# A change to a kernel

A Trainium2 kernel in Tile for eight cores. Each change is traced through the code before it is run; then its result is given, and at the end why.

## The inputs

From the reference program:

~~~python
kernel_name = 'mk_adj_preln_d2_adj_512_3db684'
~~~

The reference program's inputs, by name, type and shape, before any split over the cores:

~~~text
x: bfloat16 [4096, 512]
adj: bfloat16 [4096, 4096]
L0_gnn_W: bfloat16 [8, 512, 64]
L0_gnn_a_origin: bfloat16 [8, 64]
L0_gnn_a_dst: bfloat16 [8, 64]
L1_gnn_Wks: bfloat16 [8, 512, 64]
L1_gnn_Wqs: bfloat16 [8, 512, 64]
L1_gnn_Wvs: bfloat16 [8, 512, 64]
L1_gnn_Wo: bfloat16 [8, 64, 512]
~~~

## The kernel

This version passes the check below.

~~~python
from contextlib import ExitStack
import concourse.bass as bass
from concourse import mybir
from concourse.masks import make_identity
from concourse.replica_groups import CoreAddress, get_dma_mask_from_physical, logical_to_physical_core_id
BF = mybir.dt.bfloat16
F32 = mybir.dt.float32
U32 = mybir.dt.uint32
I32 = mybir.dt.int32
ALU = mybir.AluOpType
ACT = mybir.ActivationFunctionType
AX = mybir.AxisListType
ENG = mybir.EngineType
GROUPS = [list(range(8))]
ROUND = 12582912.0
NT = 4
START = ((0, 4, 6), (0, 4, 6), (0, 0, 6), (0, 0, 5))
NS = (9, 9, 8, 8)
OFF = (0, NS[0], NS[0] + NS[1], NS[0] + NS[1] + NS[2])
NSUM = sum(NS)
PARTS = ((0, 16), (16, 24), (24, 32))
AW = 130
KVW = 512 + 8 * 65
def input_shard_spec():
    return {}
def kernel(tc, ins, outs):
    nc = tc.nc
    x, adj, out = ins["x"], ins["adj"], outs[0]
    W0, a_dst = ins["L0_gnn_W"], ins["L0_gnn_a_dst"]
    Wk, Wq, Wv, Wo = (ins["L1_gnn_" + n] for n in ("Wks", "Wqs", "Wvs", "Wo"))
    pid = nc.sync.partition_id()
    adjTd = [nc.dram_tensor(f"adjTd{t}", [4097, AW], BF) for t in range(NT)]
    kvd = nc.dram_tensor("kvd", [4097, KVW], BF)
    outd = nc.dram_tensor("outd", [NT - 1, 8, 128, 512], BF)
    outl = nc.dram_tensor("outl", [2, 8, 128, 256], BF)
    nc.scalar.preload_act_table_set("natural_log_exp_and_others")
    with tc.sbuf_pool(name="keep", bufs=1) as kp, tc.sbuf_pool(name="work", bufs=2) as wp, \
            tc.psum_pool(name="ps", bufs=2) as pp, tc.manual_schedule(engines={ENG.SP, ENG.Pool}), ExitStack() as ctx:
        xt = kp.tile([128, NT, 512], BF, name="xt")
        nc.sync.dma_start(out=xt[:], in_=x[:].rearrange("(k t c) f -> c k t f", t=NT, c=8)[bass.ds(pid, 1)])
        ab = kp.tile([128, 8, 64], BF, name="ab")
        nc.scalar.dma_start(out=ab[:], in_=a_dst[:].rearrange('h d -> (h d)').unsqueeze(0).to_broadcast([128, 512]))
        w0 = kp.tile([128, 8, 4, 64], BF, name="w0")
        nc.sync.dma_start(out=w0[:], in_=W0[:].rearrange("h (p k) d -> p h k d", k=4))
        zrow = kp.tile([1, KVW], BF, name="zrow")
        nc.vector.memset(zrow[:], 0.0)
        nc.sync.dma_start(out=kvd[0:1, :], in_=zrow[:])
        for t in range(NT):
            nc.scalar.dma_start(out=adjTd[t][0:1, :], in_=zrow[:, 0:AW])
        ident = kp.tile([128, AW], BF, name="ident")
        nc.vector.memset(ident[:, 128:AW], 1.0)
        make_identity(nc, ident[:, 0:128])
        idn = ident[:, 0:128]
        eps = kp.tile([128, 1], F32, name="eps")
        nc.vector.memset(eps[:], 1e-5)
        early = tc.sbuf_pool(name="early", bufs=1)
        ep = early.__enter__()
        adjn = ep.tile([128, NT, 4096], BF, name="adjn")
        av = adj[:].rearrange("(k t c) j -> c k t j", t=NT, c=8)
        for t in range(NT):
            nc.sync.dma_start(out=adjn[:, t, :], in_=av[bass.ds(pid, 1), :, t, :])
        G = kp.tile([128, NT, 520], BF, name="G")
        Gall = [kp.tile([128, 8, 520], BF, name=f"Gall{t}") for t in range(NT)]
        KV = kp.tile([128, NT, KVW], BF, name="KV")
        adjT = kp.tile([128, NT, 32, AW], BF, name="adjT")
        x1 = kp.tile([128, NT, 512], F32, name="x1")
        QT = kp.tile([128, 4, 512], BF, name="QT")
        masks = kp.tile([128, NSUM, AW], BF, name="masks")
        idx_m = kp.tile([128, NSUM], I32, name="idx_m")
        idx_kv = kp.tile([128, NSUM], I32, name="idx_kv")
        tri = ep.tile([128, 128], BF, name="tri")
        nc.gpsimd.memset(tri[:], 1.0)
        nc.gpsimd.affine_select(out=tri[:], in_=tri[:], pattern=[[1, 128]], compare_op=ALU.is_gt, fill=0.0, base=0, channel_multiplier=-1)
        slots = ep.tile([128, max(NS)], BF, name="slots")
        nc.gpsimd.iota(slots[:], pattern=[[1, max(NS)]], base=0, channel_multiplier=0, allow_small_or_imprecise_dtypes=True)
        iok = ep.tile([128, 1], F32, name="iok")
        nc.gpsimd.iota(iok[:], pattern=[[0, 1]], base=0, channel_multiplier=1, allow_small_or_imprecise_dtypes=True)
        ikt = ep.tile([128, 32], BF, name="ikt")
        nc.gpsimd.iota(ikt[:], pattern=[[1, 32]], base=1, channel_multiplier=0, allow_small_or_imprecise_dtypes=True)
        onesm = ep.tile([128, 128], BF, name="onesm")
        nc.gpsimd.memset(onesm[:], 1.0)
        ioa = ep.tile([128, 128, 32], BF, name="ioa")
        nc.gpsimd.iota(ioa[:], pattern=[[1, 128], [0, 32]], base=0, channel_multiplier=0, allow_small_or_imprecise_dtypes=True)
        onesf = ep.tile([128, 32], F32, name="onesf")
        nc.gpsimd.memset(onesf[:], 1.0)
        nc.gpsimd.memset(KV[:, :, 512:].rearrange("p t (h e) -> p t h e", e=65)[:, :, :, 64:65], 1.0)
        cc_cm = tc.collective(
            replica_groups=GROUPS,
            shared_outs=[g[:] for g in Gall] + [kvd[:], outd[:], outl[:]],
            sems=3 * NT + 1,
        )
        cc = cc_cm.__enter__()
        def ln_stats(srcs):
            n = len(srcs)
            mv = wp.tile([128, n, 2], F32, name="mv")
            for i, s in enumerate(srcs):
                st = wp.tile([128, 6], F32, name="st")
                nc.vector.bn_stats(out=st[:], in_=s)
                nc.vector.bn_aggr(out=mv[:, i, :], in_=st[:])
            rs = wp.tile([128, n, 2], F32, name="rs")
            nc.scalar.activation(rs[:, :, 0], mv[:, :, 1], ACT.Ln, bias=eps[:])
            nc.scalar.activation(rs[:, :, 0], rs[:, :, 0], ACT.Exp, scale=-0.5)
            nc.vector.scalar_tensor_tensor(out=rs[:, :, 1], in0=mv[:, :, 0], scalar=-1.0, in1=rs[:, :, 0], op0=ALU.mult, op1=ALU.mult)
            return rs
        def norm_T(src, rs, hT):
            hn = wp.tile([128, 512], BF, name="hn")
            nc.vector.tensor_scalar(out=hn[:], in0=src, scalar1=rs[:, 0:1], scalar2=rs[:, 1:2], op0=ALU.mult, op1=ALU.add)
            pt = pp.tile([128, 4, 128], BF, name="pt", tag="tr")
            hv = hn[:].rearrange("q (i k) -> q k i", k=4)
            for k in range(4):
                nc.tensor.transpose(pt[:, k, :], hv[:, k, :], idn)
            nc.scalar.activation(hT, pt[:], ACT.Relu)
        rs0 = ln_stats([xt[:, t, :] for t in range(NT)])
        wtmp = wp.tile([128, 8, 4, 64], BF, name="wtmp", bufs=1)
        nc.vector.tensor_tensor(out=wtmp[:], in0=w0[:], in1=ab[:].unsqueeze(2).to_broadcast([128, 8, 4, 64]), op=ALU.mult)
        wa = kp.tile([128, 4, 8], BF, name="wa")
        waf = wp.tile([128, 8, 4], F32, name="waf", bufs=1)
        nc.vector.tensor_reduce(out=waf[:], in_=wtmp[:], op=ALU.add, axis=AX.X)
        nc.vector.tensor_copy(wa[:], waf[:].rearrange("p h k -> p k h"))
        for t in range(NT):
            hT0 = wp.tile([128, 4, 128], BF, name="hT0")
            norm_T(xt[:, t, :], rs0[:, t, :], hT0[:])
            pt8 = pp.tile([128, 1, 8], F32, name="pt8", tag="tr")
            for k in range(4):
                nc.tensor.matmul(pt8[:, 0, 0:8], hT0[:, k, :], wa[:, k, :], start=(k == 0), stop=(k == 3))
            pm = pp.tile([128, 8, 64], F32, name="pm", tag="tr")
            for k in range(4):
                nc.tensor.matmul(pm[:], hT0[:, k, :], w0[:, :, k, :], start=(k == 0), stop=(k == 3))
            nc.scalar.activation(G[:, t, 512:520], pt8[:, 0, 0:8], ACT.Exp)
            nc.vector.tensor_tensor(
                out=G[:, t, 0:512].rearrange("p (h d) -> p h d", h=8), in0=pm[:],
                in1=G[:, t, 512:520].unsqueeze(2).to_broadcast([128, 8, 64]), op=ALU.mult)
            n = cc.remote_dma_broadcast_einops(Gall[t][:], G[:, t, :], remote_sem=cc.sems[t], repeat="R p f -> S p R f")
            cc.wait_inc(cc.sems[t], n, acquire=[Gall[t][:]])
        wk = kp.tile([128, 8, 4, 64], BF, name="wk")
        wqp = kp.tile([128, 4, 8, 64], BF, name="wqp")
        wv = kp.tile([128, 8, 4, 64], BF, name="wv")
        wo = kp.tile([128, 4, 512], BF, name="wo")
        weights = (
            (wk, Wk[:].rearrange("h (p k) d -> p h k d", k=4)), (wv, Wv[:].rearrange("h (p k) d -> p h k d", k=4)),
            (wqp, Wq[:].rearrange("h (p k) d -> p k h d", k=4)), (wo, Wo[:].rearrange("(p two) d o -> (two d) p o", two=2)))
        a4 = adjn[:].rearrange("q t (k kt) -> q t kt k", kt=32)
        EVAC = ("sv", "sv", "ssv", "s")
        lists = [dict() for _ in range(NT)]
        def transpose_adj(t, g0=0, g1=6):
            for g in range(g0, g1):
                k0 = 6 * g
                nk = min(6, 32 - k0)
                spare = t < 2 and g % 3 == 2
                pt = pp.tile([128, 2, 512], F32, name="pta", tag="acc2" if spare else "s", bufs=1 if spare else 2)
                for u in range(nk):
                    nc.tensor.matmul(pt[:, u // 3, (u % 3) * AW:(u % 3 + 1) * AW], a4[:, t, k0 + u, :], ident[:], start=True, stop=True)
                if nk == 6:
                    src = pt[:, :, 0:3 * AW]
                    dst = adjT[:, t, k0:k0 + 6, :].rearrange("p (b u) q -> p b (u q)", b=2)
                else:
                    src = pt[:, 0, 0:nk * AW]
                    dst = adjT[:, t, k0:k0 + nk, :].rearrange("p u q -> p (u q)")
                e = EVAC[t][g % len(EVAC[t])]
                if e == "s":
                    nc.scalar.copy(dst, src)
                else:
                    (nc.vector if e == "v" else nc.gpsimd).tensor_copy(dst, src)
        def store_adj(t):
            nc.sync.dma_start(out=adjTd[t][1:, :].rearrange("(k kt) q -> k kt q", kt=32), in_=adjT[:, t, :, :])
        def load_weight(n):
            nc.sync.dma_start(out=weights[n][0][:], in_=weights[n][1])
        def list_counts(t):
            L = lists[t]
            fl = L["fl"] = ep.tile([128, 32], F32, name="fl", bufs=2)
            nc.vector.tensor_scalar(out=fl[:], in0=adjT[:, t, :, 128], scalar1=1.0, scalar2=None, op0=ALU.min)
            inc = L["inc"] = ep.tile([128, 32], F32, name="inc", bufs=2)
            tot = ep.tile([128, 3], BF, name="tot", bufs=2)
            for u, (a, b) in enumerate(PARTS):
                nc.vector.tensor_tensor_scan(out=inc[:, a:b], data0=onesf[:, a:b], data1=fl[:, a:b], initial=0.0, op0=ALU.mult, op1=ALU.add)
                nc.vector.tensor_copy(tot[:, u:u + 1], inc[:, b - 1:b])
            pb = pp.tile([128, 6], F32, name="pb", tag="tr")
            nc.tensor.matmul(pb[:, 0:3], tri[:], tot[:], start=True, stop=True)
            nc.tensor.matmul(pb[:, 3:6], onesm[:], tot[:], start=True, stop=True)
            base = L["base"] = ep.tile([128, 6], F32, name="base", bufs=2)
            nc.vector.tensor_copy(base[:], pb[:])
            for u in range(2):
                nc.vector.tensor_scalar(out=base[:, 3 + u:4 + u], in0=base[:, 3 + u:4 + u], scalar1=128.0 * START[t][u + 1], scalar2=None, op0=ALU.max)
                nc.vector.tensor_tensor(out=base[:, u + 1:u + 2], in0=base[:, u + 1:u + 2], in1=base[:, 3 + u:4 + u], op=ALU.add)
                nc.vector.tensor_tensor(out=base[:, 4 + u:5 + u], in0=base[:, 4 + u:5 + u], in1=base[:, 3 + u:4 + u], op=ALU.add)
        def list_slots(t):
            L = lists[t]
            fl, inc, base = L["fl"], L["inc"], L["base"]
            pos = ep.tile([128, 32], F32, name="pos", bufs=2)
            for u, (a, b) in enumerate(PARTS):
                nc.vector.scalar_tensor_tensor(out=pos[:, a:b], in0=inc[:, a:b], scalar=base[:, u:u + 1], in1=fl[:, a:b], op0=ALU.add, op1=ALU.mult)
            nc.vector.tensor_scalar(out=pos[:], in0=pos[:], scalar1=-1.0, scalar2=None, op0=ALU.add)
            hi = ep.tile([128, 32], F32, name="hi", bufs=2)
            nc.vector.tensor_scalar(out=hi[:], in0=pos[:], scalar1=-63.75, scalar2=1.0 / 128, op0=ALU.add, op1=ALU.mult)
            nc.vector.tensor_scalar(out=hi[:], in0=hi[:], scalar1=ROUND, scalar2=-ROUND, op0=ALU.add, op1=ALU.add)
            lo = ep.tile([128, 32], BF, name="lo", bufs=2)
            nc.vector.scalar_tensor_tensor(out=lo[:], in0=hi[:], scalar=-128.0, in1=pos[:], op0=ALU.mult, op1=ALU.add)
            hib = ep.tile([128, 32], BF, name="hib", bufs=2)
            nc.vector.tensor_copy(hib[:], hi[:])
            ns = NS[t]
            oneh = ep.tile([128, 32, max(NS)], BF, name="oneh", bufs=2)
            nc.vector.tensor_tensor(out=oneh[:, :, 0:ns], in0=hib[:].unsqueeze(2).to_broadcast([128, 32, ns]),
                                    in1=slots[:, 0:ns].unsqueeze(1).to_broadcast([128, 32, ns]), op=ALU.is_equal)
            rhs = L["rhs"] = ep.tile([128, 32, 2, max(NS)], BF, name="rhs", bufs=2)
            nc.vector.tensor_scalar(out=rhs[:, :, 0, 0:ns], in0=oneh[:, :, 0:ns], scalar1=iok[:], scalar2=None, op0=ALU.mult)
            nc.vector.tensor_tensor(out=rhs[:, :, 1, 0:ns], in0=oneh[:, :, 0:ns], in1=ikt[:].unsqueeze(2).to_broadcast([128, 32, ns]), op=ALU.mult)
            oh = L["oh"] = ep.tile([128, 128, 32], BF, name="oh", bufs=2)
            nc.vector.tensor_tensor(out=oh[:], in0=lo[:].unsqueeze(1).to_broadcast([128, 128, 32]), in1=ioa[:], op=ALU.is_equal)
        def list_keys(t):
            ns, oh, rhs = NS[t], lists[t]["oh"], lists[t]["rhs"]
            pl = pp.tile([128, 2, max(NS)], F32, name="pl", tag="tr")
            for kt in range(32):
                nc.tensor.matmul(pl[:, :, 0:ns], oh[:, :, kt], rhs[:, kt, :, 0:ns], start=(kt == 0), stop=(kt == 31))
            li = ep.tile([128, max(NS)], F32, name="li", bufs=2)
            nc.vector.tensor_copy(li[:, 0:ns], pl[:, 1, 0:ns])
            c = slice(OFF[t], OFF[t] + ns)
            nc.vector.scalar_tensor_tensor(out=idx_m[:, c], in0=pl[:, 0, 0:ns], scalar=32.0, in1=li[:, 0:ns], op0=ALU.mult, op1=ALU.add)
            nc.vector.scalar_tensor_tensor(out=li[:, 0:ns], in0=li[:, 0:ns], scalar=128.0, in1=pl[:, 0, 0:ns], op0=ALU.mult, op1=ALU.add)
            nc.vector.tensor_scalar(out=idx_kv[:, c], in0=li[:, 0:ns], scalar1=-127.0, scalar2=0.0, op0=ALU.add, op1=ALU.max)
        def gather_masks(t):
            for c in range(NS[t]):
                i = OFF[t] + c
                nc.gpsimd.indirect_dma_start(
                    out=masks[:, i, :], out_offset=None, in_=adjTd[t][:],
                    in_offset=bass.IndirectOffsetOnAxis(ap=idx_m[:, i:i + 1].bitcast(U32), axis=0))
        accs, hTs = {}, {}
        def aggregate(t, k0, k1):
            if k0 == 0:
                accs[t] = pp.tile([128, 2, 512], F32, name="acc", tag="s" if t % 2 else "acc2", bufs=2 if t % 2 else 1)
            for kt in range(k0, k1):
                l = adjT[:, t, kt, 0:128]
                g = Gall[kt // 8]
                nc.tensor.matmul(accs[t][:, 0, :], l, g[:, kt % 8, 0:512], start=(kt == 0), stop=(kt == 31))
                nc.tensor.matmul(accs[t][:, 1, 0:8], l, g[:, kt % 8, 512:520], start=(kt == 0), stop=(kt == 31))
        def residual(t):
            acc = accs.pop(t)
            rd = wp.tile([128, 8], F32, name="rd")
            nc.vector.reciprocal(rd[:], acc[:, 1, 0:8])
            x1t = x1[:, t, :]
            nc.vector.tensor_tensor(out=x1t.rearrange("p (h d) -> p h d", h=8), in0=acc[:, 0, :].rearrange("p (h d) -> p h d", h=8),
                                    in1=rd[:].unsqueeze(2).to_broadcast([128, 8, 64]), op=ALU.mult)
            nc.vector.tensor_tensor(out=x1t, in0=x1t, in1=xt[:, t, :], op=ALU.add)
            return ln_stats([x1t])
        def normed(t, rs):
            hTs[t] = wp.tile([128, 4, 128], BF, name="hT")
            norm_T(x1[:, t, :], rs[:, 0, :], hTs[t][:])
        def project_qkv(t):
            hT = hTs.pop(t)
            pkv = pp.tile([128, 2, 512], F32, name="pkv", tag="s")
            for u, w in enumerate((wk, wv)):
                for k in range(4):
                    nc.tensor.matmul(pkv[:, u, :], hT[:, k, :], w[:, :, k, :], start=(k == 0), stop=(k == 3))
            nc.scalar.copy(KV[:, t, 0:512], pkv[:, 0, :])
            nc.vector.tensor_copy(KV[:, t, 512:].rearrange("p (h e) -> p h e", e=65)[:, :, 0:64], pkv[:, 1, :].rearrange("p (h d) -> p h d", h=8))
            dst = kvd[1 + 1024 * t:1025 + 1024 * t, :].rearrange("(R p) f -> R p f", R=8)
            n = cc.remote_dma_broadcast_einops(dst, KV[:, t, :], remote_sem=cc.sems[NT + t], repeat="R p f -> S R p f")
            cc.wait_inc(cc.sems[NT + t], n, acquire=[dst])
            pq = pp.tile([128, 4, 128], F32, name="pq", tag="tr")
            for p in range(4):
                for k in range(4):
                    nc.tensor.matmul(pq[:, p, :], wqp[:, k, 2 * p:2 * p + 2, :].rearrange("p h d -> p (h d)"), hT[:, k, :], start=(k == 0), stop=(k == 3))
            nc.scalar.copy(QT[:, :, t * 128:(t + 1) * 128], pq[:])
        order = tc.manual_schedule(engines={ENG.PE})
        order.__enter__()
        transpose_adj(0)
        transpose_adj(1)
        store_adj(1)
        store_adj(0)
        list_counts(0)
        list_slots(0)
        transpose_adj(2)
        store_adj(2)
        for n in range(4):
            load_weight(n)
        list_counts(1)
        transpose_adj(3, 0, 2)
        list_slots(1)
        for g in range(2, 6):
            aggregate(0, 2 * g - 4, 2 * g - 2)
            transpose_adj(3, g, g + 1)
        store_adj(3)
        list_keys(0)
        gather_masks(0)
        list_counts(2)
        aggregate(0, 8, 20)
        list_slots(2)
        list_keys(1)
        gather_masks(1)
        list_counts(3)
        aggregate(0, 20, 32)
        rs = residual(0)
        list_slots(3)
        aggregate(1, 0, 6)
        list_keys(2)
        aggregate(1, 6, 15)
        normed(0, rs)
        aggregate(1, 15, 19)
        project_qkv(0)
        gather_masks(2)
        aggregate(1, 19, 24)
        list_keys(3)
        aggregate(1, 24, 32)
        early.__exit__(None, None, None)
        rs = residual(1)
        aggregate(2, 0, 15)
        normed(1, rs)
        aggregate(2, 15, 19)
        project_qkv(1)
        gather_masks(3)
        aggregate(2, 19, 32)
        outv = out[:].rearrange("(k t r) f -> t r k f", t=NT, r=8)
        def send(cc, t, pieces):
            for arm in tc.SwitchCoreId([ENG.Pool, ENG.SP], n=128):
                lead = arm.logical - arm.logical % 8
                phys = [logical_to_physical_core_id(lead + r, arm.node_id_4) for r in range(8)]
                root = CoreAddress.from_physical(phys[0])
                engines = [get_dma_mask_from_physical(p, phys[0]) for p in phys]
                me = arm.logical % 8
                for Y, dst, sem, _ in pieces:
                    cc.remote_dma(dst[me], Y[:], remote_sem=sem, pid=root.pnc, routing_id=root.rid, dma_engine_mask=engines[me])
                if me == 0:
                    for _, dst, sem, o in pieces:
                        cc.wait_inc(sem, sum(m.bit_count() for m in engines), acquire=[dst])
                        nc.sync.dma_start(out=o, in_=dst)
        seq = [(t, c) for t, c0, c1 in ((0, 0, 4), (1, 0, 6), (0, 4, 9), (1, 6, 9), (2, 0, 8), (3, 0, 8)) for c in range(c0, c1)]
        N = len(seq)
        AHEAD = 11
        ap_ = ctx.enter_context(tc.sbuf_pool(name="att", bufs=3))
        gp = ctx.enter_context(tc.sbuf_pool(name="gat", bufs=AHEAD + 5))
        ends = {max(i for i in range(N) if seq[i][0] == t): t for t in range(NT)}
        kvs, kTs, Pms, avs, os_, Ys, ready = {}, {}, {}, {}, {}, {}, {}
        part = [wp.tile([128, 2, 260], F32, name=f"part{t}", bufs=1) for t in range(2)]
        def slot(i):
            return OFF[seq[i][0]] + seq[i][1]
        def gather(i):
            kvs[i] = gp.tile([128, KVW], BF, name="kv")
            nc.gpsimd.indirect_dma_start(
                out=kvs[i][:], out_offset=None, in_=kvd[0:1 + 128 * PARTS[max(u for u in range(3) if seq[i][1] >= START[seq[i][0]][u])][1], :],
                in_offset=bass.IndirectOffsetOnAxis(ap=idx_kv[:, slot(i):slot(i) + 1].bitcast(U32), axis=0))
        def keys(i):
            pt = pp.tile([128, 4, 128], BF, name="ptk", tag="tr")
            for p in range(4):
                nc.tensor.transpose(pt[:, p, :], kvs[i][:, p * 128:(p + 1) * 128], idn)
            kTs[i] = ap_.tile([128, 4, 128], BF, name="kT")
            nc.vector.tensor_copy(kTs[i][:], pt[:])
        def scores(i):
            t = seq[i][0]
            kT = kTs.pop(i)
            s = pp.tile([128, 2, 4, 128], F32, name="s", tag="s")
            for p in range(4):
                for u in range(2):
                    nc.tensor.matmul(s[:, u, p, :], kT[64 * u:64 * u + 64, p, :], QT[64 * u:64 * u + 64, p, t * 128:(t + 1) * 128], start=True, stop=True)
            P = ap_.tile([128, 8, 128], BF, name="P")
            nc.scalar.activation(P[:], s[:].rearrange("k u p q -> k (u p) q"), ACT.Exp, scale=0.125)
            Pms[i] = ap_.tile([128, 2, 4, 128], BF, name="Pm", bufs=5)
            nc.vector.tensor_tensor(out=Pms[i][:].rearrange("k u p q -> k (u p) q"), in0=P[:],
                                    in1=masks[:, slot(i), 0:128].unsqueeze(1).to_broadcast([128, 8, 128]), op=ALU.mult)
        def first(i):
            return i == 0 or (seq[i - 1][0] != seq[i][0])
        def last(i):
            return i == N - 1 or (seq[i + 1][0] != seq[i][0])
        def values(i):
            t = seq[i][0]
            if first(i):
                avs[t] = pp.tile([128, 2, 512], F32, name="av", tag="acc2", bufs=1)
            accv = avs[t][:, :, 0:260].rearrange("p b (h e) -> p b h e", e=65)
            Pm, kv = Pms.pop(i), kvs.pop(i)
            for h in range(8):
                nc.tensor.matmul(accv[:, h // 4, h % 4, :], Pm[:, h % 2, h // 2, :], kv[:, 512 + 65 * h:577 + 65 * h],
                                 start=(first(i) and h % 4 == 0), stop=last(i), skip_group_check=True)
            if last(i) and i not in ends:
                nc.scalar.copy(part[t][:], avs.pop(t)[:, :, 0:260])
        def norm(t):
            acc = avs.pop(t)
            sums = ap_.tile([128, 2, 260], F32, name="sums", bufs=2)
            if t < 2:
                nc.vector.tensor_tensor(out=sums[:], in0=acc[:, :, 0:260], in1=part[t][:], op=ALU.add)
            else:
                nc.scalar.copy(sums[:], acc[:, :, 0:260])
            sv = sums[:].rearrange("p b (h e) -> p (b h) e", e=65)
            rd = wp.tile([128, 8], F32, name="rd1")
            nc.vector.reciprocal(rd[:], sv[:, :, 64])
            os_[t] = ap_.tile([128, 8, 64], BF, name="o", bufs=2)
            nc.vector.tensor_tensor(out=os_[t][:], in0=sv[:, :, 0:64], in1=rd[:].unsqueeze(2).to_broadcast([128, 8, 64]), op=ALU.mult)
        def finish(t):
            acc = avs.pop(t)
            py = pp.tile([128, 2, 512], F32, name="pyl", tag="s")
            oT = ap_.tile([128, 4, 128], BF, name="oT", bufs=2)
            for u in range(2):
                sv = acc[:, u, 0:260].rearrange("p (h e) -> p h e", e=65)
                rd = wp.tile([128, 4], F32, name="rdl")
                nc.vector.reciprocal(rd[:], sv[:, :, 64])
                o = ap_.tile([128, 4, 64], BF, name="ol", bufs=2)
                nc.vector.tensor_tensor(out=o[:], in0=sv[:, :, 0:64], in1=rd[:].unsqueeze(2).to_broadcast([128, 4, 64]), op=ALU.mult)
                pt = pp.tile([128, 2, 128], BF, name="ptl", tag="tr")
                of = o[:].rearrange("q h d -> q (h d)")
                for p in range(2):
                    nc.tensor.transpose(pt[:, p, :], of[:, p * 128:(p + 1) * 128], idn)
                nc.scalar.copy(oT[:, 2 * u:2 * u + 2, :], pt[:])
            for v in range(2):
                for p in range(4):
                    nc.tensor.matmul(py[:, v, 0:256], oT[:, p, :], wo[:, p, 256 * v:256 * v + 256], start=(p == 0), stop=(p == 3))
                Y = ap_.tile([128, 256], BF, name="Yl", bufs=2)
                nc.vector.tensor_tensor(out=Y[:], in0=py[:, v, 0:256], in1=x1[:, t, 256 * v:256 * v + 256], op=ALU.add)
                Ys[t, v] = Y
        def norm_T1(t):
            pt = pp.tile([128, 4, 128], BF, name="pto", tag="tr")
            of = os_[t][:].rearrange("q h d -> q (h d)")
            for p in range(4):
                nc.tensor.transpose(pt[:, p, :], of[:, p * 128:(p + 1) * 128], idn)
            os_[t] = ap_.tile([128, 4, 128], BF, name="oT", bufs=2)
            nc.scalar.copy(os_[t][:], pt[:])
        def project(t):
            oT = os_.pop(t)
            py = pp.tile([128, 512], F32, name="py", tag="tr")
            for p in range(4):
                nc.tensor.matmul(py[:], oT[:, p, :], wo[:, p, :], start=(p == 0), stop=(p == 3))
            Ys[t] = ap_.tile([128, 512], BF, name="Y", bufs=2)
            nc.vector.tensor_tensor(out=Ys[t][:], in0=py[:], in1=x1[:, t, :], op=ALU.add)
        todo, after, state = [], {}, dict(hold=False, g=0, k=0)
        def gathers(n):
            while state["g"] < min(n, N):
                gather(state["g"])
                state["g"] += 1
        def transposed(n):
            while state["k"] < min(n, N):
                keys(state["k"])
                state["k"] += 1
        def step(i):
            transposed(i + 2)
            if i < N:
                scores(i)
                todo.append(i)
            if state["hold"]:
                state["hold"] = False
            else:
                while len(todo) > 2 or (todo and i >= N):
                    j = todo.pop(0)
                    values(j)
                    if j in ends:
                        if j == N - 1:
                            finish(ends[j])
                            send(cc, ends[j], [(Ys.pop((ends[j], v)), outl[v], cc.sems[3 * NT - 1 + v], outv[ends[j]][:, :, 256 * v:256 * v + 256]) for v in range(2)])
                            break
                        norm(ends[j])
                        after[i + 2] = (norm_T1, ends[j])
                        after[i + 4] = (project, ends[j])
                    if last(j):
                        state["hold"] = i < N
                        break
            if i in after:
                stage, t = after.pop(i)
                stage(t)
                if stage is project:
                    ready[t] = i
            for t in list(Ys):
                if i >= ready[t] + (2 if i + AHEAD >= N else 2 + AHEAD):
                    send(cc, t, [(Ys.pop(t), outd[t], cc.sems[2 * NT + t], outv[t])])
        rs = residual(2)
        aggregate(3, 0, 15)
        normed(2, rs)
        aggregate(3, 15, 19)
        gathers(8)
        project_qkv(2)
        aggregate(3, 19, 30)
        transposed(2)
        aggregate(3, 30, 32)
        rs = residual(3)
        for i in range(3):
            step(i)
        gathers(12)
        normed(3, rs)
        project_qkv(3)
        i = 3
        while i < N or todo or after or Ys:
            gathers(i + AHEAD + 1)
            step(i)
            i += 1
        order.__exit__(None, None, None)
        cc_cm.__exit__(None, None, None)
~~~

## The check

Each version is built for the chip and then run in the instruction-level simulator with its race detector on. The run must end, and the outputs must be finite and agree with the reference within bounds. A version can fail by a data race, a semaphore race, a deadlock, NaN or inf, wrong values, a read of memory that it has not written, or a refusal by the build. The simulator fills memory that was never written with NaN and refuses most reads of bytes that still belong to an earlier tile. Tile gives a tile its slot at its first write; tiles of one tag take their slots in the order in which the code first writes them, while other ready work may be reordered; a deadlock over slots is found when the kernel is built.

## Change 1, to the kernel above

~~~diff
--- before.py
+++ after.py
@@ -13,6 +13,7 @@
 ENG = mybir.EngineType
 GROUPS = [list(range(8))]
 ROUND = 12582912.0
+LIMIT = 1e25
 NT = 4
 START = ((0, 4, 6), (0, 4, 6), (0, 0, 6), (0, 0, 5))
 NS = (9, 9, 8, 8)
@@ -32,8 +33,13 @@
     adjTd = [nc.dram_tensor(f"adjTd{t}", [4097, AW], BF) for t in range(NT)]
     kvd = nc.dram_tensor("kvd", [4097, KVW], BF)
     outd = nc.dram_tensor("outd", [NT - 1, 8, 128, 512], BF)
-    outl = nc.dram_tensor("outl", [2, 8, 128, 256], BF)
+    outl = [nc.dram_tensor(f"outl{v}", [8, 128, 256 + 2 * v], BF) for v in range(2)]
     nc.scalar.preload_act_table_set("natural_log_exp_and_others")
+    flag_pool = tc.sbuf_pool(name="flag", bufs=1)
+    fp = flag_pool.__enter__()
+    okall = fp.tile([128, 8, 2], BF, name="okall")
+    nc.gpsimd.memset(okall[:], 1.0)
+    bad = fp.tile([1, 1], I32, name="bad")
     with tc.sbuf_pool(name="keep", bufs=1) as kp, tc.sbuf_pool(name="work", bufs=2) as wp, \
             tc.psum_pool(name="ps", bufs=2) as pp, tc.manual_schedule(engines={ENG.SP, ENG.Pool}), ExitStack() as ctx:
         xt = kp.tile([128, NT, 512], BF, name="xt")
@@ -59,6 +65,11 @@
         av = adj[:].rearrange("(k t c) j -> c k t j", t=NT, c=8)
         for t in range(NT):
             nc.sync.dma_start(out=adjn[:, t, :], in_=av[bass.ds(pid, 1), :, t, :])
+        diag = kp.tile([128, NT], BF, name="diag")
+        a = adj[:]
+        nc.sync.dma_start(out=diag[:], in_=bass.AP(a.tensor, a.offset + pid * 4097, [[32 * 4097, 128], [8 * 4097, NT], [1, 1]]))
+        rden = kp.tile([128, 2, NT, 8], F32, name="rden")
+        okv = kp.tile([128, 3 + NT], F32, name="okv")
         G = kp.tile([128, NT, 520], BF, name="G")
         Gall = [kp.tile([128, 8, 520], BF, name=f"Gall{t}") for t in range(NT)]
         KV = kp.tile([128, NT, KVW], BF, name="KV")
@@ -86,7 +97,7 @@
         nc.gpsimd.memset(KV[:, :, 512:].rearrange("p t (h e) -> p t h e", e=65)[:, :, :, 64:65], 1.0)
         cc_cm = tc.collective(
             replica_groups=GROUPS,
-            shared_outs=[g[:] for g in Gall] + [kvd[:], outd[:], outl[:]],
+            shared_outs=[g[:] for g in Gall] + [kvd[:], outd[:], outl[0][:], outl[1][:]],
             sems=3 * NT + 1,
         )
         cc = cc_cm.__enter__()
@@ -183,6 +194,7 @@
                 nc.vector.tensor_scalar(out=base[:, 3 + u:4 + u], in0=base[:, 3 + u:4 + u], scalar1=128.0 * START[t][u + 1], scalar2=None, op0=ALU.max)
                 nc.vector.tensor_tensor(out=base[:, u + 1:u + 2], in0=base[:, u + 1:u + 2], in1=base[:, 3 + u:4 + u], op=ALU.add)
                 nc.vector.tensor_tensor(out=base[:, 4 + u:5 + u], in0=base[:, 4 + u:5 + u], in1=base[:, 3 + u:4 + u], op=ALU.add)
+            nc.vector.tensor_scalar(out=okv[:, 3 + t:4 + t], in0=base[:, 5:6], scalar1=128.0 * NS[t], scalar2=None, op0=ALU.is_le)
         def list_slots(t):
             L = lists[t]
             fl, inc, base = L["fl"], L["inc"], L["base"]
@@ -234,11 +246,11 @@
                 nc.tensor.matmul(accs[t][:, 1, 0:8], l, g[:, kt % 8, 512:520], start=(kt == 0), stop=(kt == 31))
         def residual(t):
             acc = accs.pop(t)
-            rd = wp.tile([128, 8], F32, name="rd")
-            nc.vector.reciprocal(rd[:], acc[:, 1, 0:8])
+            rd = rden[:, 0, t, :]
+            nc.vector.reciprocal(rd, acc[:, 1, 0:8])
             x1t = x1[:, t, :]
             nc.vector.tensor_tensor(out=x1t.rearrange("p (h d) -> p h d", h=8), in0=acc[:, 0, :].rearrange("p (h d) -> p h d", h=8),
-                                    in1=rd[:].unsqueeze(2).to_broadcast([128, 8, 64]), op=ALU.mult)
+                                    in1=rd.unsqueeze(2).to_broadcast([128, 8, 64]), op=ALU.mult)
             nc.vector.tensor_tensor(out=x1t, in0=x1t, in1=xt[:, t, :], op=ALU.add)
             return ln_stats([x1t])
         def normed(t, rs):
@@ -321,7 +333,9 @@
                 if me == 0:
                     for _, dst, sem, o in pieces:
                         cc.wait_inc(sem, sum(m.bit_count() for m in engines), acquire=[dst])
-                        nc.sync.dma_start(out=o, in_=dst)
+                        if len(pieces) > 1 and dst is pieces[1][1]:
+                            nc.sync.dma_start(out=okall[:], in_=dst[:, :, 256:258].rearrange("r p f -> p r f"))
+                        nc.sync.dma_start(out=o, in_=dst[:, :, 0:o.shape[-1]])
         seq = [(t, c) for t, c0, c1 in ((0, 0, 4), (1, 0, 6), (0, 4, 9), (1, 6, 9), (2, 0, 8), (3, 0, 8)) for c in range(c0, c1)]
         N = len(seq)
         AHEAD = 11
@@ -378,20 +392,34 @@
             else:
                 nc.scalar.copy(sums[:], acc[:, :, 0:260])
             sv = sums[:].rearrange("p b (h e) -> p (b h) e", e=65)
-            rd = wp.tile([128, 8], F32, name="rd1")
-            nc.vector.reciprocal(rd[:], sv[:, :, 64])
+            rd = rden[:, 1, t, :]
+            nc.vector.reciprocal(rd, sv[:, :, 64])
             os_[t] = ap_.tile([128, 8, 64], BF, name="o", bufs=2)
-            nc.vector.tensor_tensor(out=os_[t][:], in0=sv[:, :, 0:64], in1=rd[:].unsqueeze(2).to_broadcast([128, 8, 64]), op=ALU.mult)
+            nc.vector.tensor_tensor(out=os_[t][:], in0=sv[:, :, 0:64], in1=rd.unsqueeze(2).to_broadcast([128, 8, 64]), op=ALU.mult)
+        def within(out1, v, shape):
+            ge = wp.tile(shape, F32, name="ge")
+            nc.vector.tensor_scalar(out=ge[:], in0=v, scalar1=1.0 / LIMIT, scalar2=None, op0=ALU.is_ge)
+            nc.vector.scalar_tensor_tensor(out=ge[:], in0=v, scalar=LIMIT, in1=ge[:], op0=ALU.is_le, op1=ALU.mult)
+            nc.vector.tensor_reduce(out=out1, in_=ge[:], op=ALU.min, axis=AX.XY if len(shape) == 3 else AX.X)
+        def check_early():
+            ge = wp.tile([128, NT, 8], F32, name="geg")
+            nc.vector.tensor_scalar(out=ge[:], in0=G[:, :, 512:520], scalar1=LIMIT, scalar2=None, op0=ALU.is_le)
+            nc.vector.tensor_reduce(out=okv[:, 0:1], in_=ge[:], op=ALU.min, axis=AX.XY)
+            within(okv[:, 1:2], rden[:].rearrange("p l t h -> p (l t h)")[:, 0:64 - 8], [128, 64 - 8])
+            dg = wp.tile([128, NT], F32, name="dg")
+            nc.vector.tensor_scalar(out=dg[:], in0=diag[:], scalar1=1.0, scalar2=None, op0=ALU.is_equal)
+            nc.vector.tensor_reduce(out=okv[:, 2:3], in_=dg[:], op=ALU.min, axis=AX.X)
+            nc.vector.tensor_reduce(out=okv[:, 0:1], in_=okv[:], op=ALU.min, axis=AX.X)
         def finish(t):
             acc = avs.pop(t)
             py = pp.tile([128, 2, 512], F32, name="pyl", tag="s")
             oT = ap_.tile([128, 4, 128], BF, name="oT", bufs=2)
             for u in range(2):
                 sv = acc[:, u, 0:260].rearrange("p (h e) -> p h e", e=65)
-                rd = wp.tile([128, 4], F32, name="rdl")
-                nc.vector.reciprocal(rd[:], sv[:, :, 64])
+                rd = rden[:, 1, t, 4 * u:4 * u + 4]
+                nc.vector.reciprocal(rd, sv[:, :, 64])
                 o = ap_.tile([128, 4, 64], BF, name="ol", bufs=2)
-                nc.vector.tensor_tensor(out=o[:], in0=sv[:, :, 0:64], in1=rd[:].unsqueeze(2).to_broadcast([128, 4, 64]), op=ALU.mult)
+                nc.vector.tensor_tensor(out=o[:], in0=sv[:, :, 0:64], in1=rd.unsqueeze(2).to_broadcast([128, 4, 64]), op=ALU.mult)
                 pt = pp.tile([128, 2, 128], BF, name="ptl", tag="tr")
                 of = o[:].rearrange("q h d -> q (h d)")
                 for p in range(2):
@@ -400,8 +428,11 @@
             for v in range(2):
                 for p in range(4):
                     nc.tensor.matmul(py[:, v, 0:256], oT[:, p, :], wo[:, p, 256 * v:256 * v + 256], start=(p == 0), stop=(p == 3))
-                Y = ap_.tile([128, 256], BF, name="Yl", bufs=2)
-                nc.vector.tensor_tensor(out=Y[:], in0=py[:, v, 0:256], in1=x1[:, t, 256 * v:256 * v + 256], op=ALU.add)
+                Y = ap_.tile([128, 256 + 2 * v], BF, name=f"Yl{v}", bufs=1)
+                if v == 1:
+                    within(okv[:, 1:2], rden[:, 1, t, :], [128, 8])
+                    nc.vector.tensor_tensor(out=Y[:, 256:258], in0=okv[:, 0:1].to_broadcast([128, 2]), in1=okv[:, 1:2].to_broadcast([128, 2]), op=ALU.mult)
+                nc.vector.tensor_tensor(out=Y[:, 0:256], in0=py[:, v, 0:256], in1=x1[:, t, 256 * v:256 * v + 256], op=ALU.add)
                 Ys[t, v] = Y
         def norm_T1(t):
             pt = pp.tile([128, 4, 128], BF, name="pto", tag="tr")
@@ -440,7 +471,7 @@
                     if j in ends:
                         if j == N - 1:
                             finish(ends[j])
-                            send(cc, ends[j], [(Ys.pop((ends[j], v)), outl[v], cc.sems[3 * NT - 1 + v], outv[ends[j]][:, :, 256 * v:256 * v + 256]) for v in range(2)])
+                            send(cc, ends[j], [(Ys.pop((ends[j], v)), outl[v][:], cc.sems[3 * NT - 1 + v], outv[ends[j]][:, :, 256 * v:256 * v + 256]) for v in range(2)])
                             break
                         norm(ends[j])
                         after[i + 2] = (norm_T1, ends[j])
@@ -475,6 +506,166 @@
         while i < N or todo or after or Ys:
             gathers(i + AHEAD + 1)
             step(i)
+            if i == N:
+                check_early()
             i += 1
         order.__exit__(None, None, None)
         cc_cm.__exit__(None, None, None)
+        okp = fp.tile([128, 1], BF, name="okp")
+        nc.vector.tensor_reduce(out=okp[:], in_=okall[:], op=ALU.min, axis=AX.XY)
+        pf = pp.tile([1, 1], F32, name="pf", tag="tr")
+        ones = kp.tile([128, 1], BF, name="ones")
+        nc.gpsimd.memset(ones[:], 1.0)
+        nc.tensor.matmul(pf[:], okp[:], ones[:], start=True, stop=True)
+        nc.vector.tensor_scalar(out=bad[:], in0=pf[:], scalar1=127.5, scalar2=None, op0=ALU.is_lt)
+    again = nc.values_load(bad[0:1, 0:1], min_val=0, max_val=1)
+    with tc.If(again > 0):
+        dense(tc, ins, out)
+    flag_pool.__exit__(None, None, None)
+def dense(tc, ins, out):
+    nc = tc.nc
+    x, adj = ins["x"], ins["adj"]
+    mxd = nc.dram_tensor("mxd", [4096, 512], BF)
+    sd = nc.dram_tensor("sd", [4096, 8], F32)
+    td = nc.dram_tensor("td", [8, 4096], F32)
+    x1d = nc.dram_tensor("x1d", [4096, 512], F32)
+    kd = nc.dram_tensor("kd", [128, 4, 4096], BF)
+    qd = nc.dram_tensor("qd", [128, 4, 4096], BF)
+    vd = nc.dram_tensor("vd", [4096, 512], BF)
+    with tc.sbuf_pool(name="dense", bufs=1) as dp, tc.psum_pool(name="dps", bufs=2) as pp:
+        ident = dp.tile([128, 128], BF, name="dident")
+        make_identity(nc, ident[:])
+        identf = dp.tile([128, 128], F32, name="didentf")
+        make_identity(nc, identf[:])
+        eps = dp.tile([128, 1], F32, name="deps")
+        nc.vector.memset(eps[:], 1e-5)
+        def weight(name):
+            w = dp.tile([128, 4, 8, 64], BF, name="w" + name)
+            for k in range(4):
+                nc.sync.dma_start(out=w[:, k, :, :], in_=ins[name][:, 128 * k:128 * k + 128, :].rearrange("h p d -> p h d"))
+            return w
+        def spread(name):
+            a = dp.tile([128, 8, 64], BF, name="a" + name)
+            nc.sync.dma_start(out=a[:], in_=ins[name][:].rearrange("h d -> (h d)").unsqueeze(0).to_broadcast([128, 512]))
+            return a
+        def transpose4(dst, src):
+            pt = pp.tile([128, 4, 128], BF, name="dpt")
+            for k in range(4):
+                nc.tensor.transpose(pt[:, k, :], src[:, 128 * k:128 * k + 128], ident[:])
+            nc.scalar.copy(dst, pt[:])
+        def normed_T(src):
+            st = dp.tile([128, 6], F32, name="dst")
+            nc.vector.bn_stats(out=st[:], in_=src)
+            mv = dp.tile([128, 2], F32, name="dmv")
+            nc.vector.bn_aggr(out=mv[:], in_=st[:])
+            rs = dp.tile([128, 2], F32, name="drs")
+            nc.scalar.activation(rs[:, 0:1], mv[:, 1:2], ACT.Ln, bias=eps[:])
+            nc.scalar.activation(rs[:, 0:1], rs[:, 0:1], ACT.Exp, scale=-0.5)
+            nc.vector.scalar_tensor_tensor(out=rs[:, 1:2], in0=mv[:, 0:1], scalar=-1.0, in1=rs[:, 0:1], op0=ALU.mult, op1=ALU.mult)
+            hn = dp.tile([128, 512], BF, name="dhn")
+            nc.scalar.activation(hn[:], src, ACT.Relu, scale=rs[:, 0:1], bias=rs[:, 1:2])
+            hT = dp.tile([128, 4, 128], BF, name="dhT")
+            transpose4(hT[:], hn[:])
+            return hT
+        def times(hT, w):
+            pm = pp.tile([128, 512], F32, name="dpm")
+            for k in range(4):
+                nc.tensor.matmul(pm[:], hT[:, k, :], w[:, k, :, :], start=(k == 0), stop=(k == 3))
+            return pm
+        def softmax_rows(logits, rest):
+            m = dp.tile([128, 1], F32, name="dm")
+            nc.vector.tensor_reduce(out=m[:], in_=logits, op=ALU.max, axis=AX.X)
+            nc.vector.tensor_scalar(out=m[:], in0=m[:], scalar1=-1.0, scalar2=None, op0=ALU.mult)
+            P = dp.tile([128, 4096], BF, name="dP")
+            nc.scalar.activation(P[:], logits, ACT.Exp, bias=m[:])
+            den = dp.tile([128, 1], F32, name="dden")
+            nc.vector.tensor_reduce(out=den[:], in_=P[:], op=ALU.add, axis=AX.X)
+            nc.vector.reciprocal(den[:], den[:])
+            acc = pp.tile([128, 64], F32, name="dacc")
+            for g in range(8):
+                PT = dp.tile([128, 4, 128], BF, name="dPT", bufs=2)
+                transpose4(PT[:], P[:, 512 * g:512 * g + 512])
+                for k in range(4):
+                    kt = 4 * g + k
+                    nc.tensor.matmul(acc[:], PT[:, k, :], rest(kt), start=(kt == 0), stop=(kt == 31))
+            return acc, den
+        w0, wk, wq, wv = (weight(n) for n in ("L0_gnn_W", "L1_gnn_Wks", "L1_gnn_Wqs", "L1_gnn_Wvs"))
+        ao, ad = spread("L0_gnn_a_origin"), spread("L0_gnn_a_dst")
+        wo = dp.tile([128, 4, 512], BF, name="dwo")
+        nc.sync.dma_start(out=wo[:], in_=ins["L1_gnn_Wo"][:].rearrange("(p two) d o -> (two d) p o", two=2))
+        rowsv = dp.tile([128, 32, 512], BF, name="drows")
+        big = dp.tile([128, 4096], F32, name="dbig")
+        logits = dp.tile([128, 4096], F32, name="dlogits")
+        an = dp.tile([128, 4096], BF, name="dan")
+        xt = dp.tile([128, 512], BF, name="dxt")
+        x1 = dp.tile([128, 512], F32, name="dx1")
+        with tc.For_i(0, 4096, 128) as i:
+            nc.sync.dma_start(out=xt[:], in_=x[bass.ds(i, 128), :])
+            hT = normed_T(xt[:])
+            pm = times(hT, w0)
+            mb = dp.tile([128, 8, 64], BF, name="dmb")
+            nc.scalar.copy(mb[:], pm[:].rearrange("p (h d) -> p h d", h=8))
+            nc.sync.dma_start(out=mxd[bass.ds(i, 128), :], in_=mb[:].rearrange("p h d -> p (h d)"))
+            for a, first in ((ao, True), (ad, False)):
+                pr = dp.tile([128, 8, 64], F32, name="dpr")
+                nc.vector.tensor_tensor(out=pr[:], in0=pm[:].rearrange("p (h d) -> p h d", h=8), in1=a[:], op=ALU.mult)
+                sc = dp.tile([128, 8], F32, name="dsc")
+                nc.vector.tensor_reduce(out=sc[:], in_=pr[:], op=ALU.add, axis=AX.X)
+                if first:
+                    nc.sync.dma_start(out=sd[bass.ds(i, 128), :], in_=sc[:])
+                else:
+                    pt = pp.tile([8, 128], F32, name="dacc")
+                    nc.tensor.transpose(pt[:], sc[:], identf[:])
+                    tt = dp.tile([8, 128], F32, name="dtt")
+                    nc.vector.tensor_copy(tt[:], pt[:])
+                    nc.sync.dma_start(out=td[:, bass.ds(i, 128)], in_=tt[:])
+        nc.sync.dma_start(out=rowsv[:], in_=mxd[:].rearrange("(kt p) f -> p kt f", p=128))
+        with tc.For_i(0, 4096, 128) as i:
+            nc.sync.dma_start(out=xt[:], in_=x[bass.ds(i, 128), :])
+            nc.sync.dma_start(out=an[:], in_=adj[bass.ds(i, 128), :])
+            sc = dp.tile([128, 8], F32, name="dsc")
+            nc.sync.dma_start(out=sc[:], in_=sd[bass.ds(i, 128), :])
+            nc.vector.tensor_scalar(out=an[:], in0=an[:], scalar1=0.0, scalar2=None, op0=ALU.is_gt)
+            nc.vector.tensor_scalar(out=big[:], in0=an[:], scalar1=-1.0, scalar2=1e30, op0=ALU.add, op1=ALU.mult)
+            for h in range(8):
+                nc.sync.dma_start(out=logits[:], in_=td[h:h + 1, :].to_broadcast([128, 4096]))
+                nc.vector.scalar_tensor_tensor(out=logits[:], in0=logits[:], scalar=sc[:, h:h + 1], in1=big[:], op0=ALU.add, op1=ALU.add)
+                acc, rden = softmax_rows(logits[:], lambda kt: rowsv[:, kt, 64 * h:64 * h + 64])
+                nc.vector.scalar_tensor_tensor(out=x1[:, 64 * h:64 * h + 64], in0=acc[:], scalar=rden[:], in1=xt[:, 64 * h:64 * h + 64], op0=ALU.mult, op1=ALU.add)
+            nc.sync.dma_start(out=x1d[bass.ds(i, 128), :], in_=x1[:])
+            hT = normed_T(x1[:])
+            vb = dp.tile([128, 512], BF, name="dvb")
+            nc.scalar.copy(vb[:], times(hT, wv)[:])
+            nc.sync.dma_start(out=vd[bass.ds(i, 128), :], in_=vb[:])
+            for w, d in ((wk, kd), (wq, qd)):
+                rb = dp.tile([128, 512], BF, name="drb")
+                nc.scalar.copy(rb[:], times(hT, w)[:])
+                rT = dp.tile([128, 4, 128], BF, name="drT")
+                transpose4(rT[:], rb[:])
+                nc.sync.dma_start(out=d[:, :, bass.ds(i, 128)], in_=rT[:])
+        nc.sync.dma_start(out=rowsv[:], in_=vd[:].rearrange("(kt p) f -> p kt f", p=128))
+        KT = dp.tile([128, 4, 4096], BF, name="dKT")
+        nc.sync.dma_start(out=KT[:], in_=kd[:])
+        with tc.For_i(0, 4096, 128) as i:
+            QT = dp.tile([128, 4, 128], BF, name="drT")
+            nc.sync.dma_start(out=QT[:], in_=qd[:, :, bass.ds(i, 128)])
+            nc.sync.dma_start(out=x1[:], in_=x1d[bass.ds(i, 128), :])
+            nc.sync.dma_start(out=an[:], in_=adj[bass.ds(i, 128), :])
+            nc.vector.tensor_tensor(out=an[:, bass.ds(i, 128)], in0=an[:, bass.ds(i, 128)], in1=ident[:], op=ALU.max)
+            nc.vector.tensor_scalar(out=big[:], in0=an[:], scalar1=-1.0, scalar2=1e16, op0=ALU.add, op1=ALU.mult)
+            o = dp.tile([128, 512], BF, name="dvb")
+            for h in range(8):
+                r = slice(64 * (h % 2), 64 * (h % 2) + 64)
+                for c in range(8):
+                    ps = pp.tile([128, 512], F32, name="dpm")
+                    nc.tensor.matmul(ps[:], QT[r, h // 2, :], KT[r, h // 2, 512 * c:512 * c + 512], start=True, stop=True)
+                    nc.vector.scalar_tensor_tensor(out=logits[:, 512 * c:512 * c + 512], in0=ps[:], scalar=0.125, in1=big[:, 512 * c:512 * c + 512], op0=ALU.mult, op1=ALU.add)
+                acc, rden = softmax_rows(logits[:], lambda kt: rowsv[:, kt, 64 * h:64 * h + 64])
+                nc.vector.tensor_scalar(out=o[:, 64 * h:64 * h + 64], in0=acc[:], scalar1=rden[:], scalar2=None, op0=ALU.mult)
+            oT = dp.tile([128, 4, 128], BF, name="dhT")
+            transpose4(oT[:], o[:])
+            py = pp.tile([128, 512], F32, name="dpm")
+            for p in range(4):
+                nc.tensor.matmul(py[:], oT[:, p, :], wo[:, p, :], start=(p == 0), stop=(p == 3))
+            nc.vector.tensor_tensor(out=xt[:], in0=py[:], in1=x1[:], op=ALU.add)
+            nc.sync.dma_start(out=out[bass.ds(i, 128), :], in_=xt[:])
~~~

### Trace

1. The diff, hunk by hunk.
 - `LIMIT`: a constant.
 - `outl`: becomes two DRAM tensors, [8,128,256] and [8,128,258].
 - A `flag` pool: `okall` [128,8,2], `bad` [1,1].
 - `keep` gains `diag`, `rden` [128,2,NT,8] and `okv` [128,7].
 - `shared_outs`: lists the two `outl` tensors.
 - `list_counts`: writes `okv[:, 3 + t]`.
 - `residual`, `norm`, `finish`: put their reciprocals into `rden` in place of `rd`, `rd1`, `rdl`.
 - `send`: the root loads `okall` from columns 256:258 and slices `dst`.
 - New functions `within` and `check_early`. In `finish`, Y gets tags `Yl0`, `Yl1`, and piece 1 gets two flag columns.
 - Main loop: `check_early()` after `step(i)` when `i == N`.
 - Tail: reduction of `okall`, a matmul into `pf` (tag "tr"), `bad`, a `values_load`, `tc.If` and `dense`.

2. Space in the late phase, in bytes per partition.
 - `keep`: 128368 before (xt 4096, ab 1024, w0 4096, zrow 2064, ident and eps 264, G 4160, Gall 33280, KV 8256, adjT 33280, x1 8192, QT 4096, masks 8840, indices 272, wa 64, weights 16384), plus 8 + 256 + 28 + 2 = 128662.
 - `work`: mv, st, rs 176, hn, hT0, hT 6144, wtmp 4096, waf 128, part 4160, making 14704; plus ge 448, geg 256, dg 32, making 15440.
 - `att`: kT 3072, P 6144, Pm 10240, sums 4160, o 2048, oT 2048, ol 1024, Yl0 and Yl1 1028, Y 2048, making 31812.
 - `gat`: 16 × 2064 = 33024.
 With about 36 for `flag` the sum is 208974, against about 208 KiB = 212992. Rounding of the small tiles takes some hundreds. It fits by close to 4 KB.

3. Space in the early phase. `early` holds adjn 32768, ioa 8192, oh 16384, rhs 2304, oneh 1152 and about 2.1 KB of small tiles, near 62.9 KB. With 128662 and 15440 this is about 207 KB. No refusal from here.

4. `diag`: does the access stay inside `adj`? The rows are 32k + 8t + c, which matches `"(k t c) j"`. Element (r, r) lies at 4097·r, so steps 32·4097 and 8·4097 and offset `pid * 4097` are right. The largest is r = 4095, the last element. The source is DRAM, so a later dim may step across rows, as it does here. It closes on that arithmetic.

5. `okv[:, 3 + t]`: `list_counts` runs for t = 0 to 3 in the main order, so columns 3, 4, 5, 6 are written well before attention. Input `base[:, 5:6]` comes from the copy of `pb`, so it is written. Columns 0, 1, 2 have no writer there; their writers must be `check_early` and `finish`.

6. `rden`: `residual(t)` writes [0,t] for all four t. `norm(t)` writes [1,0], [1,1], [1,2]; `finish(3)` writes [1,3] in two halves. `check_early` reads the first 56 values, which is l = 0 entire and l = 1 for t = 0 to 2. `within(okv[:, 1:2], rden[:, 1, t, :], ...)` in `finish` reads [1,3] after both halves. All these reads have an earlier writer.

7. When does `finish` run, relative to `check_early`? `finish` reads `okv[:, 0:1]` in `nc.vector.tensor_tensor(out=Y[:, 256:258], in0=okv[:, 0:1]...`. The only writers of column 0 are the two reductions in `check_early`. N = 4 + 6 + 5 + 3 + 8 + 8 = 34. Steps by hand:
 - Step 0: todo [0]. Step 1: [0,1]. Step 2: three entries, values(0). So step i pops i − 2.
 - Middle, t = 2 ends at index 25: step 27 pops 25, `last` sets hold and breaks. Step 28 skips, todo [26,27,28]. Step 29 pops 26 and 27, leaving [28,29].
 - Step 33: todo [31,32,33], pops 31, leaving [32,33].
 - Loop test at i = 34: `i < N` is false, `todo` is not empty, so `step(34)` runs. `todo and i >= N` lets it pop 32 (not last) and then 33.
 - j = 33 = N − 1 is in `ends`: `finish(3)` is called, then `send`, then `break`.
 Only after `step(34)` returns does `if i == N: check_early()` run. Thus `finish` is traced before `check_early`.

8. Could a held step push the last values to step 35? Hold is set only by `last(j)`. Before 33 the final such j is 25, and its hold is used up at step 28. `state["hold"]` is False at step 34, so there is no delay.

9. Could the scheduler order `check_early` first? Dependencies follow the order of the code. The write of `okv[:, 0:1]` in `check_early` comes after its read in `finish`, so it is a write after a read and must wait for that read. Column 0 therefore cannot hold a value at the read. There is no memset of `okv`, and columns 3 to 6 are other bytes.

10. What happens to those bytes? They are memory never written, filled with NaN by the simulator. On every core the flag product reads them; were nothing to stop that read, the two columns of Y would become NaN and travel to `outl[1]`, and on the root to `okall`, `okp` and `pf`. The output columns 0:256 do not depend on them. The comparison with 127.5 would probably give `bad` = 0, so the output alone might look right, but the unwritten read has already taken place.

11. `send`: `pieces[1][1]` is the same object as `dst` in the second trip, so `okall` is loaded once, after `wait_inc` with `acquire=[dst]`. Slices `dst[:, :, 0:o.shape[-1]]` give 256 or 512 columns. `Y` for v = 1 is [128,258] and `outl[1][me]` is [128,258], so shapes match. On cores other than the root, `okall` keeps its memset of 1.0.

12. Tail: `pf` is a [1,1] fp32 matmul of [128,1] by [128,1]; all-ones gives 128 > 127.5. VectorE reads PSUM and writes `bad` in SBUF as int32, which is legal. `values_load` sits outside the `manual_schedule` block, and its input has a writer.

13. `dense`: PSUM tags dpt, dpm and dacc at two buffers each take six banks of eight, after `ps` is closed. SBUF is near 150 KB, with the large pools closed. Its instructions are built whether or not they run. VectorE takes at most one PSUM input in each two-input op there (such as `ps` with `big`, `acc` with `xt`, `py` with `x1`), which the Trainium skill's PSUM page allows. The lines show no refusal.

14. Weighing. The read of `okv[:, 0:1]` before any write is certain on every schedule and on every core. It is met before any NaN it would spread, so an unwritten read ranks above a NaN report. Space, shapes and waits look sound. The forecast is a failure on the read of memory that was never written, with NaN on the way as the nearest other label.

Verdict before the run: it reads memory that it has not written, or goes out of bounds (chance of passing: 6 in 100).

### Result

The version read memory that it had not written, or went out of bounds.

~~~text
concourse.bass_interp.WorkerFailure: Worker process crashed during simulation: 1 (exit code 1), 2 (exit code 1), 3 (exit code 1), 4 (exit code 1), 5 (exit code 1), 6 (exit code 1), 7 (exit code 1), 8 (exit code 1)
Worker 1 raised RuntimeError: Attempt to read data for sbuf tensor okv_146 (id: 17) accessed memory that's uninitialized
(The other workers' errors are in this exception's `raised`, and on stderr.)
~~~

## Trying a fix

Steps 7 and 9 found it: `okv_146` is `okv`, whose column 0 only `check_early` writes. The repair must trace that call after `norm(2)` in `step(27)` and before `finish(3)` in `step(34)`; after `step(33)` satisfies both and keeps every flag's meaning.

~~~diff
--- before.py
+++ after.py
@@ -507,5 +507,5 @@
             gathers(i + AHEAD + 1)
             step(i)
-            if i == N:
+            if i == N - 1:
                 check_early()
             i += 1
~~~

With `i == 33` the call reads reciprocals already written: the first 56 values of `rden` stop short of the part for t = 3. Its final reduction has all seven columns of `okv` written, and `finish` then finds column 0. No tile or byte is added. The remaining risk is the tail, which the first fault kept from running: `values_load`, the branch around `dense`, or a flag that is 0 on valid inputs. Chance of passing: 85 in 100.

The patched version passed the check.

The pass confirms that the moved call supplies column 0 in time and that the tail runs. It does not show whether the body of `dense` ran, and the patched version was not run on a chip. The patch cures the fault and gives up no part of the change. The forecast's "stop short of the part for t = 3" is loose to the point of false: the 56 values include `rden[:, 0, 3, :]` and leave out only `rden[:, 1, 3, :]`.

## Why change 1 failed

The deciding rule, that memory must be written before it is read, comes from the stated check and the message. The message names the tensor only; that the bytes are column 0, and that the read comes first in code order, follows from the printed lines. Before the change there was no flag: `finish` read only values that the code had written above it.

On a chip (not run) the flag would be multiplied by leftover SBUF bytes, and the results of `check_early` would reach no reader, so the guard would be broken.

The trace in hindsight. The forecast was right, and by the true cause. Step 7 decided it, running the loop to `step(34)`; step 9 closed the escape by reordering.

Step 10's "would probably give `bad` = 0" is a guess about NaN in the minimum, the matmul and the comparison; the run stopped at the read and does not settle it. The patched version's pass settles the doubts of steps 2, 3, 11 and 12 about space and shapes for this check, and shows that the flag path runs, but not which value `bad` took. It likewise shows that `dense` builds (step 13). The trace named no second fault.

To carry over. When a change adds a flag that one late function consumes and another produces, run the driving loop's last trips by hand and check that the producer is called before the consumer, since a call placed after `step(i)` comes after everything that step traced.
